# decoder layer: self-attention, latent cross-attention and LoRA feed-forward over sixteen batches

A Trainium2 kernel in raw Bass, and a series of changes to it. Each change is traced through the code, then its result is given.

The layer runs over eight pairs of batches in bodies 0 to 8, of which bodies 1 to 6 form a hardware loop that covers two bodies a round; a prologue does the first steps of pair 0. The sync, tensor, scalar and vector engines walk the same table STEPS, group by group, so one body mixes self-attention of pair i + 1, cross-attention scores of batches 2i - 1 and 2i, the maxima of batches 2i and 2i + 1, and the end of pair i - 1. The tensor engine writes small results into the two banks mi_ps, as BANK assigns them, and uses separate banks for scores, maxima and sums; the scalar and vector engines read them out. The sync queue loads weights and inputs and spreads the latents and maxima, while gpsimd adds up exponentials and computes the inverse deviations. Semaphores alone order the engines: `due` turns a count for one body into the count of the current loop round.

## The inputs

The reference program's inputs, by name, type and shape:

~~~text
x: float32 [16, 56, 512]
ctx_4096: float32 [16, 1500, 512]
L0_attn_wq: float32 [512, 512]
L0_attn_wk: float32 [512, 128]
L0_attn_wv: float32 [512, 128]
L0_attn_wo: float32 [512, 512]
L0_xattn_Wq_d: float32 [512, 64]
L0_xattn_W_qk: float32 [64, 512]
L0_xattn_Wkv_d: float32 [512, 32]
L0_xattn_Wv_u: float32 [32, 512]
L0_ffn_gate: float32 [8, 16]
L0_ffn_kernel: float32 [512, 512]
L0_ffn_bias: float32 [512]
L0_ffn_lora_A: float32 [16, 32, 512]
L0_ffn_lora_B: float32 [16, 512, 32]
L0_ffn_lora_A_shared: float32 [32, 512]
L0_ffn_lora_B_shared: float32 [512, 32]
~~~

## The kernel

This version passes the check below. Parts that the changes do not touch are left out, as marked.

~~~python
from contextlib import ExitStack
import concourse.bass as bass
from concourse import mybir
F32 = mybir.dt.float32
F32R = mybir.dt.float32r
ALU = mybir.AluOpType
ACT = mybir.ActivationFunctionType
AX = mybir.AxisListType
B, S, D = 16, 56, 512
PAIRS = B // 2
SLOT = 64
CH = D // 128
G, R, HD = 8, 4, 16
H, L = 16, 32
LQ = D // 8
NK = 1500
KT = NK // 4
KC = 125
KG = KT // KC
HN = H * S
HALF = HN // 2
ROWT = HN // 128
KP = NK // 3
PIECES = ROWT * 3
RANK, NL = 32, 16
EPS = 1e-5
NEG = -1e30
PR = 8
STB = 3
GROUPS = 2 * KG
ADDS = 4 * KG - 1
LOOP_BODIES = 2
FIRST_LOOPED, LAST_LOOPED = 1, 6
IDENT_MADE, MASKS_MADE, PADS_MADE, ALL_MADE = 2, 6, 12, 14
PIECES_IN = [3, 3, 3, 3, 0, 0, 0, 3, 3, 0, 3, 0]
STEPS = [
    [("Ah", "a"), ("M", 1), ("A", "a"), ("M", 1), ("L0", "n"), ("N0", "n")],
    [("CT", "a"), ("T1", "n"), ("M", 2)],
    [("K", "n"), ("M", 1), ("Qh", "n"), ("M", 1), ("Q1", "n"), ("M", 2)],
    [("S0", "n"), ("M", 1), ("S1", "n"), ("S2", "n"), ("S3", "n"), ("SM0", "n"), ("SM1", "n")],
    [("MT", "m"), ("SE0", "n"), ("Ah", "b"), ("A", "b"), ("SE1", "n"), ("SN0", "n")],
    [("CT", "b"), ("SN1", "n")],
    [("V", "n"), ("P0", "n"), ("M", 1), ("P1", "n"), ("P2", "n"), ("P3", "n"), ("XC", "f"), ("M", 2)],
    [("O1", "n"), ("M", 1), ("Y", "f"), ("M", 1)],
    [("DN", "f"), ("M", 1), ("Wh", "n"), ("M", 2), ("W1", "n"), ("M", 1), ("DT", "f"), ("N1", "n")],
    [("YT", "f"), ("T2", "n"), ("CQ", "n"), ("M", 1)],
    [("N2", "f"), ("H0", "n"), ("M", 1), ("T3", "f"), ("H1", "n"), ("F1", "f"), ("M", 1), ("H2", "n")],
    [("MT", "o"), ("H3", "n"), ("Fh", "f"), ("F2", "f")],
]
BANK = {"Ah": (0, 1), "A": (0, 1), "Qh": 1, "Wh": 0, "Fh": 0, "T1": 0, "CT": (0, 1), "K": 0,
        "Q1": 1, "S0": 0, "S1": 1, "S2": 0, "S3": 1, "MT": 1,
        "V": 1, "P0": 0, "P1": 1, "P2": 0, "P3": 1, "O1": 0, "Y": 1, "W1": 0, "DN": 1, "DT": 1, "YT": 1,
        "T2": 0, "CQ": 0, "T3": 0, "H0": 1, "H1": 1, "F1": 0, "F2": 0, "H2": 0, "H3": 1}
def steps_of(i, g):
    done = sum(PIECES_IN[g // GROUPS * GROUPS:g + 1])
    done += sum(w for h in range(g // GROUPS * GROUPS, g) for name, w in STEPS[h] if name == "M")
    for name, w in STEPS[g]:
        if name == "M":
            if 2 * i + g // GROUPS < B:
                yield name, range(done, done + w)
            done += w
            continue
        n = {"n": i + 1, "f": i - 1, "a": 2 * i + 1, "b": 2 * i + 2, "m": 2 * i, "o": 2 * i + 1}[w]
        if 0 <= n < (PAIRS if w in "nf" else B):
            yield name, n
def pieces_within(g):
    done = sum(PIECES_IN[g // GROUPS * GROUPS:g])
    done += sum(w for h in range(g // GROUPS * GROUPS, g) for name, w in STEPS[h] if name == "M")
    return range(done, done + PIECES_IN[g])
def decoder_layer(nc, x, ctx_t, wq, wk, wv, wo, wq_d, w_qk, wkv_d, wv_u, gate_t, kern, bias,
                  lora_a, lora_b, lora_as, lora_bs, out):
    with ExitStack() as stack:
        rates = {}
        def sb(name, shape, dt=F32):
            return stack.enter_context(nc.sbuf_tensor(name, shape, dt))
        def bank(name):
            return stack.enter_context(nc.psum_tensor(name, [128, 512], F32))
        def sem(name, per_pair):
            s = stack.enter_context(nc.semaphore(name))
            rates[s.name] = per_pair * LOOP_BODIES
            return s
# ... lines 82 to 142 left out
        a_eff = nc.dram_tensor("a_eff", [PAIRS, D, RANK], F32).ap()
        b_eff = nc.dram_tensor("b_eff", [PAIRS, RANK, D], F32).ap()
# ... lines 145 to 207 left out
        def step_bank(name, n):
            b = BANK[name]
            return mi_ps[b[n % 2] if isinstance(b, tuple) else b]
        def lora_bank(q):
            return [*st_ps, *mx_ps, pv_ps][q % 6]
        block = stack.enter_context(nc.Block())
        def counter(at):
            def due(s, count):
                assert count > 0
                return count if at[0] is None else at[0] * rates[s.name] + count
            return due
        def run_bodies(eng, at, body):
            body(0)
            with eng.Fori(0, (LAST_LOOPED - FIRST_LOOPED + 1) // LOOP_BODIES) as rnd:
                at[0] = rnd
                for i in range(FIRST_LOOPED, FIRST_LOOPED + LOOP_BODIES):
                    body(i)
                at[0] = None
            for i in range(LAST_LOOPED + 1, PAIRS + 1):
                body(i)
        @block.sync
        def _(sp):
# ... lines 230 to 232 left out
            def pair_index(n):
                return n if at[0] is None else at[0] * LOOP_BODIES + n
            def batch_index(b):
                return b if at[0] is None else at[0] * (2 * LOOP_BODIES) + b
            def load_x(n):
                if n >= 2:
                    sp.wait_ge(ln[1], due(ln[1], 4 * (n - 2) + 1))
                for h in range(2):
                    dma(x_sb[h * SLOT:h * SLOT + S, n % 2, :], x[pair_index(n), h]).then_inc(x_in[n % 2], 16)
            def load_ctx(b):
                if b >= 2:
                    sp.wait_ge(ps["A"], due(ps["A"], b - 1))
                dma(ctx_sb[:, b % 2, :, :],
                    ctx_t[batch_index(b)].rearrange("(p c) k -> p c k", c=CH)).then_inc(ctx_in[b % 2], 16)
            def load_ab(n):
                dma(a_sb[:, :, 0:RANK],
                    a_eff[pair_index(n)].rearrange("(c p) r -> p c r", p=128)).then_inc(ab_in, 16)
                dma(b_sb[0:RANK, :], b_eff[pair_index(n)]).then_inc(ab_in, 16)
            def spread_ct(b):
                for part, dst in ((0, 0), (1, L), (0, 2 * L)):
                    if dst == 0:
                        sp.wait_ge(a_hi, due(a_hi, b + 1))
                    if dst == L:
                        sp.wait_ge(a_lo, due(a_lo, b + 1))
                    for t in range(4):
                        dma(c_st[dst:dst + L, b % 4, t * KT:(t + 1) * KT].bitcast(F32),
                            ct_hl[t * L:(t + 1) * L, part, :].bitcast(F32)).then_inc(cst_in[b % 4], 16)
            def spread_m(b):
                sp.wait_ge(mt_sb, due(mt_sb, b + 1))
                for part in range(2):
                    dma(q_st[96 + part:97 + part, b // 2 % 2, b % 2, :].bitcast(F32)
                        .rearrange("a (j p) -> a j p", p=128),
                        m_t[part * ROWT:(part + 1) * ROWT, :]).then_inc(m_in[b % 2], 16)
            def store_y(n):
                sp.wait_ge(f2_sb, due(f2_sb, n + 1))
                for h in range(2):
                    dma(out[pair_index(n), h], x3n[h * SLOT:h * SLOT + S, :]).then_inc(y_out, 16)
            sp.wait_ge(dve_c, due(dve_c, 1))
            load_x(0)
            for c in range(2):
                dma(wq_sb[:, 2 * c:2 * c + 2, :], wq[c * 256:(c + 1) * 256, :].rearrange("(c p) n -> p c n", p=128))\
                    .then_inc(w_attn, 16)
            dma(wk_sb[:, :, :], wk.rearrange("(c p) n -> p c n", p=128)).then_inc(w_attn, 16)
            dma(wv_sb[:, :, :], wv.rearrange("(c p) n -> p c n", p=128)).then_inc(w_attn, 16)
            dma(wkv_sb[:, :, :], wkv_d.rearrange("(p c) n -> p c n", c=CH)).then_inc(w_latent, 16)
            for k in range(2):
                dma(lora_raw[k], (lora_a, lora_b)[k].rearrange("n (e f) r -> (n e) (f r)", e=8)).then_inc(raw_in, 16)
            dma(g8[:, :], gate_t).then_inc(raw_in, 16)
            load_ctx(0)
            dma(wo_sb[:, :, :], wo.rearrange("(r p) n -> p r n", p=128)).then_inc(w_out, 16)
            dma(wqd_sb[:, :, :], wq_d.rearrange("(c p) n -> p c n", p=128)).then_inc(w_cross, 16)
            for k in range(3):
                dma(wqk_sb[0:LQ, :, k, :], w_qk.rearrange("p (h l) -> p h l", l=L)).then_inc(w_cross, 16)
            for t in range(4):
                dma(wvu_sb[t * L:(t + 1) * L, :], wv_u).then_inc(w_cross, 16)
            spread_ct(0)
            sp.wait_ge(lora_ps, due(lora_ps, 8))
            load_ctx(1)
            dma(kern_sb[:, :, :], kern.rearrange("(c p) n -> p c n", p=128)).then_inc(w_ffn, 16)
            sp.wait_ge(pool_c, due(pool_c, PADS_MADE))
            dma(a_sb[:, :, RANK:2 * RANK], lora_as.rearrange("(c p) r -> p c r", p=128)).then_inc(w_ffn, 16)
            dma(b_sb[RANK:2 * RANK, :], lora_bs).then_inc(w_ffn, 16)
            dma(b_sb[2 * RANK:2 * RANK + 1, :], bias).then_inc(y_out, 16)
            sp.wait_ge(eff_out, due(eff_out, 32))
            def body(i):
                if 2 * i + 2 < B:
                    load_x(i + 1)
                    load_ctx(2 * i + 2)
                for g in range(2 * GROUPS):
                    for name, n in steps_of(i, g):
                        if name == "A":
                            spread_ct(n)
                            if n % 2 and n + 2 < B:
                                load_ctx(n + 2)
                        elif name == "MT":
                            spread_m(n)
                        elif name == "Y":
                            load_ab(n)
                        elif name == "F2":
                            store_y(n)
            run_bodies(sp, at, body)
            sp.wait_ge(y_out, due(y_out, 32 * PAIRS + 16))
        @block.tensor
        def _(pe):
# ... lines 317 to 319 left out
            def four_transposes(bank_, src):
                for c in range(4):
                    last = pe.transpose(bank_[:, c * 128:(c + 1) * 128], src[:, c * 128:(c + 1) * 128], ident[:, :])
                return last
            def queries(o, heads):
                for r in heads:
                    for c in range(CH):
                        last = mm(o[:, r * 128:(r + 1) * 128], wq_sb[:, c, r * 128:(r + 1) * 128],
                                  xnt[:, c, :], start=(c == 0), stop=(c == CH - 1))
                return last
            def latents(o, slot, chunks):
                for c in chunks:
                    for t in range(4):
                        last = mm(o[t * L:(t + 1) * L, 0:KT], wkv_sb[:, c, :],
                                  ctx_sb[:, slot, c, t * KT:(t + 1) * KT], start=(c == 0), stop=(c == CH - 1))
                return last
            def step(name, n, i=0, g=0):
# ... lines 337 to 350 left out
                elif name == "V":
                    if n:
                        pe.wait_ge(mt_sb, due(mt_sb, 2 * n - 1))
                    for c in range(CH):
                        last = mm(o[:, 0:128], xnt[:, c, :], wv_sb[:, c, :], start=(c == 0), stop=(c == CH - 1))
# ... lines 356 to 389 left out
                elif name == "Wh":
                    pe.wait_ge(o1_sb, due(o1_sb, n + 1))
                    for r in range(R // 2):
                        mm(o[:, :], qt[:, r, :], wo_sb[:, r, :], start=(r == 0), stop=False)
                    return
                elif name == "W1":
                    for r in range(R // 2, R):
                        last = mm(o[:, :], qt[:, r, :], wo_sb[:, r, :], start=False, stop=(r == R - 1))
                elif name == "T2":
                    pe.wait_ge(ln[1], due(ln[1], 4 * n + 4))
                    last = four_transposes(o, xn)
                elif name == "CQ":
                    pe.wait_ge(t2_sb, due(t2_sb, n + 1))
                    for c in range(CH):
                        last = mm(o[0:LQ, 0:128], wqd_sb[:, c, :], xnt[:, c, :], start=(c == 0), stop=(c == CH - 1))
                elif name in ("H0", "H1", "H2", "H3"):
                    k = int(name[1])
                    if k == 0:
                        pe.wait_ge(cq_sb, due(cq_sb, n + 1))
                    if k == 0 and n >= 2:
                        pe.wait_ge(ln[2], due(ln[2], 5 * n - 9))
                    if k == 1:
                        pe.wait_ge(qh_lo, due(qh_lo, 4 * n + 1))
                    if k == 2 and n >= 2:
                        pe.wait_ge(f1_sb, due(f1_sb, n - 1))
                    if k == 3 and n:
                        pe.wait_ge(mt_sb, due(mt_sb, 2 * n))
                    if k == 3 and n == 0:
                        pe.wait_ge(qh_lo, due(qh_lo, 2))
                    for h in range(4):
                        head = 4 * k + h
                        last = mm(o[0:96, h * 2 * S:(h + 1) * 2 * S], wqk_sb[:, head, :, :].rearrange("p k l -> p (k l)"),
                                  cqt[:, :].rearrange("p (b s) -> p b s", b=2)[:, :, 0:S], start=True, stop=True)
                elif name == "Ah":
                    if n % 2:
                        pe.wait_ge(qh_lo, due(qh_lo, 2 * n + 2))
                    elif n:
                        pe.wait_ge(s1_sb, due(s1_sb, 2 * n + 3))
# ... lines 428 to 430 left out
                elif name == "A":
                    last = latents(o, slot, (2, 3))
                elif name == "CT":
                    pe.wait_ge(a_f, due(a_f, n + 1))
                    for k in range(KG):
                        last = pe.transpose(o[0:KC, k * 128:(k + 1) * 128], ct_f[:, k * KC:(k + 1) * KC], ident[:, :])
                elif name == "MT":
                    if n % 2 == 0 and n + 2 < B:
                        pe.wait_ge(s1_sb, due(s1_sb, 2 * n + 8))
                    if n == B - 2:
                        pe.wait_ge(ct_sb, due(ct_sb, B))
                    if n % 2 and n + 1 < B:
                        pe.wait_ge(qh_lo, due(qh_lo, 2 * n + 4))
                    pe.wait_ge(nm_step, due(nm_step, 3 * n + 3))
                    last = pe.transpose(o[0:2 * ROWT, 0:128],
                                        nm_hl[:, :, :].rearrange("p a j -> p (a j)").bitcast(F32), ident[:, :])
                elif name == "Y":
                    if n >= PAIRS - 2:
                        pe.wait_ge(mt_sb, due(mt_sb, B - PAIRS + 1 + n))
                    pe.wait_ge(ox_sb, due(ox_sb, 4 * n + 4))
                    for h in range(H):
                        t, q = h % 4, h // 4
                        last = mm(o[t * 32:(t + 1) * 32, q * 2 * S:(q + 1) * 2 * S], wvu_sb[:, h * L:(h + 1) * L],
                                  ox[:, h, :, :].rearrange("p b s -> p (b s)"), start=True, stop=True)
                elif name == "DN":
                    pe.wait_ge(yu_sb, due(yu_sb, n + 1))
                    pe.wait_ge(acc_done, due(acc_done, 4 * ADDS * (n + 1)))
                    for t in range(4):
                        last = mm(o[t * L:(t + 1) * L, :], ones[0:KC, :], acc[:, slot, t:H:4, :], start=True, stop=True)
                elif name == "DT":
                    pe.wait_ge(dn_sb, due(dn_sb, n + 1))
                    for q in range(H // 4):
                        last = mm(o[:, q * 4:(q + 1) * 4], den[:, q * 128:(q + 1) * 128], ident[:, 0:128:L],
                                  start=True, stop=True)
                elif name == "YT":
                    pe.wait_ge(r_sb, due(r_sb, n + 1))
                    pe.wait_ge(yu_sb, due(yu_sb, n + 1))
                    last = four_transposes(o, y_t[:, :, :].rearrange("p q s -> p (q s)"))
                elif name == "T3":
                    if n + 2 >= PAIRS:
                        pe.wait_ge(f2_sb, due(f2_sb, n))
                    pe.wait_ge(ln[2], due(ln[2], 5 * n + 5))
                    last = four_transposes(o, x3n)
                elif name == "F1":
                    pe.wait_ge(t3_sb, due(t3_sb, n + 1))
                    pe.wait_ge(ab_in, due(ab_in, 32 * (n + 1)))
                    for c in range(CH):
                        last = mm(o[0:2 * RANK, 0:128], a_sb[:, c, :], xnt[:, c, :],
                                  start=(c == 0), stop=(c == CH - 1))
                elif name == "Fh":
                    if n + 2 < PAIRS:
                        pe.wait_ge(qh_lo, due(qh_lo, 4 * n + 11))
                    pe.wait_ge(f1_sb, due(f1_sb, n + 1))
                    for c in range(CH // 2):
                        mm(o[:, :], xnt[:, c, :], kern_sb[:, c, :], start=(c == 0), stop=False)
                    return
                elif name == "F2":
                    for c in range(CH // 2, CH):
                        mm(o[:, :], xnt[:, c, :], kern_sb[:, c, :], start=False, stop=False)
                    last = mm(o[:, :], ax_t[:, :], b_sb[:, :], start=False, stop=True)
                last.then_inc(ps[name], 1)
            def scores(b, g, t):
                unit = b * 24 + g * 4 + t
                half, k = g // KG, g % KG
                if g == 0 and t == 0:
                    pe.wait_ge(m_in[b % 2], due(m_in[b % 2], 32 * (b // 2 + 1)))
                if unit >= STB:
                    pe.wait_ge(exp_done, due(exp_done, unit - STB + 1))
                mm(st_ps[unit % STB][0:KC, 0:HALF], c_st[:, b % 4, t * KT + k * KC:t * KT + (k + 1) * KC],
                   q_st[:, b // 2 % 2, b % 2, half * HALF:(half + 1) * HALF],
                   start=True, stop=True).then_inc(st_done, 1)
            def sums(b, g):
                half, k = g // KG, g % KG
                pe.wait_ge(exp_done, due(exp_done, b * 24 + g * 4 + 4))
                if g == 0:
                    pe.wait_ge(ct_sb, due(ct_sb, b + 1))
                if k == 0 and b * 2 + half:
                    pe.wait_ge(ox_sb, due(ox_sb, b * 2 + half))
                for t in range(4):
                    unit = b * 24 + g * 4 + t
                    last = mm(pv_ps[t * L:(t + 1) * L, 0:HALF], c_nat[:, b % 4, k, t * L:(t + 1) * L],
                              p_ring[:, unit % PR, :], start=(k == 0), stop=(k == KG - 1))
                last.then_inc(pv_done, 1)
            def maxima(b, p):
                j, k = p // 3, p % 3
                if p == 0:
                    pe.wait_ge(cst_in[b % 4], due(cst_in[b % 4], 16 * 12 * (b // 4 + 1)))
                if k == 0:
                    pe.wait_ge(qh_lo, due(qh_lo, 4 * (b // 2) + ((j + 1) * 128 - 1) // (4 * S) + 1))
                if b * PIECES + p >= 2:
                    pe.wait_ge(red_done, due(red_done, b * PIECES + p - 1))
                mm(mx_ps[(b * PIECES + p) % 2][:, 0:KP], q_st[0:96, b // 2 % 2, b % 2, j * 128:(j + 1) * 128],
                   c_st[0:96, b % 4, k * KP:(k + 1) * KP], start=True, stop=True).then_inc(mx_done, 1)
            def lora_factors():
                pe.wait_ge(raw_in, due(raw_in, 16 * 3))
                pe.wait_ge(dve_c, due(dve_c, 4))
                for q in range(8):
                    if q >= 6:
                        pe.wait_ge(lora_sb, due(lora_sb, q - 5))
                    mm(lora_bank(q)[0:64, :], gkron[:, :, :].rearrange("p i e -> p (i e)"),
                       lora_raw[q // 4][:, q % 4 * 512:(q % 4 + 1) * 512], start=True, stop=True)\
                        .then_inc(lora_ps, 1)
            pe.wait_ge(pool_c, due(pool_c, IDENT_MADE))
            step("T1", 0)
            pe.wait_ge(w_attn, due(w_attn, 16 * 4))
            for name in ("K", "Qh", "Q1", "S0", "S1", "S2", "S3"):
                step(name, 0)
            pe.wait_ge(s1_sb, due(s1_sb, 4))
            step("V", 0)
            lora_factors()
            pe.wait_ge(w_latent, due(w_latent, 16))
            step("Ah", 0)
            step("A", 0)
            step("CT", 0)
            for name in ("P0", "P1", "P2", "P3", "O1"):
                step(name, 0)
            pe.wait_ge(w_out, due(w_out, 16))
            step("Wh", 0)
            step("W1", 0)
            step("T2", 0)
            pe.wait_ge(w_cross, due(w_cross, 16 * 8))
            pe.wait_ge(pool_c, due(pool_c, PADS_MADE))
            for name in ("CQ", "H0", "H1", "H2", "H3"):
                step(name, 0)
            pe.wait_ge(w_ffn, due(w_ffn, 16 * 3))
            pe.wait_ge(y_out, due(y_out, 16))
            pe.wait_ge(lora_sb, due(lora_sb, 8))
            pe.wait_ge(pool_c, due(pool_c, ALL_MADE))
            def body(i):
                for g in range(2 * GROUPS):
                    part, gg = g // GROUPS, g % GROUPS
                    bs, bm = 2 * i - 1 + part, 2 * i + part
                    todo = pieces_within(g) if bm < B else []
                    bl, gl = (bs, gg - 1) if gg else (bs - 1, GROUPS - 1)
                    for t in range(4):
                        if 0 <= bs < B:
                            scores(bs, gg, t)
                        for p in todo[t:t + 1]:
                            maxima(bm, p)
                        if t == 1 and 0 <= bl < B:
                            sums(bl, gl)
                    for name, n in steps_of(i, g):
                        step(name, n, i, g)
            run_bodies(pe, at, body)
        @block.scalar
        def _(act):
            at = [None]
            due = counter(at)
            def copy(dst, src, scale=1.0):
                return act.activation(dst, src, ACT.Copy, scale=scale)
            def step(name, n, i=0, g=0):
                if name == "XC":
                    act.wait_ge(ln[1], due(ln[1], 4 * n + 4))
                    if n + 2 >= PAIRS:
                        act.wait_ge(f2_sb, due(f2_sb, n))
                    copy(x3[:, :], x2_sb[:, n % 2, :]).then_inc(x3_base, 1)
                    return
# ... lines 588 to 609 left out
                elif name[0] == "P":
                    copy(p1t[:, :, int(name[1]), :], o[:, :].rearrange("p (g s) -> p g s", g=4)).then_inc(pt_sb, 1)
                elif name == "O1":
                    copy(qt[:, :, :].rearrange("p r (b s) -> p b r s", b=2),
# ... lines 614 to 633 left out
                elif name == "MT":
                    if n:
                        act.wait_ge(m_in[(n - 1) % 2], due(m_in[(n - 1) % 2], 32 * ((n - 1) // 2 + 1)))
                    copy(m_t[:, :], o[0:2 * ROWT, 0:128]).then_inc(mt_sb, 1)
                elif name == "Y":
                    copy(y_t[:, :, :].rearrange("p q (b s) -> p q b s", b=2)[:, :, :, 0:S],
# ... lines 640 to 642 left out
                elif name == "T3":
                    copy(xnt[:, :, :].rearrange("p c s -> p (c s)"), o[:, :]).then_inc(t3_sb, 1)
                elif name == "F1":
                    copy(ax_t[0:2 * RANK, :], o[0:2 * RANK, 0:128]).then_inc(f1_sb, 1)
            def exponentials(b, g):
                half = g // KG
                for t in range(4):
                    unit = b * 24 + g * 4 + t
                    act.wait_ge(st_done, due(st_done, unit + 1))
                    old = unit - PR
                    if old >= 0:
                        act.wait_ge(pv_done, due(pv_done, old // 4 + 1))
                        act.wait_ge(acc_done, due(acc_done, old // 12 * ADDS + max(old % 12, 1)))
                    act.activation(p_ring[:, unit % PR, :], st_ps[unit % STB][0:KC, 0:HALF], ACT.Exp,
                                   scale=float(L) ** -0.5).then_inc(exp_done, 1)
            def out_of_sums(b, half):
                act.wait_ge(pv_done, due(pv_done, b * 6 + half * KG + KG))
                if b % 2 == 0 and half == 0 and b:
                    act.wait_ge(ps["Y"], due(ps["Y"], b // 2))
                copy(ox[:, half * 8:half * 8 + 8, b % 2, :],
                     pv_ps[:, 0:HALF].rearrange("p (h s) -> p h s", h=8)).then_inc(ox_sb, 1)
            act.wait_ge(dve_c, due(dve_c, 2))
            for name in ("T1", "Q1", "V"):
                step(name, 0)
            for q in range(8):
                act.wait_ge(lora_ps, due(lora_ps, q + 1))
                copy(lora_eff[q // 4][:, q % 4 * 512:(q % 4 + 1) * 512], lora_bank(q)[0:64, :]).then_inc(lora_sb, 1)
            act.wait_ge(lora_sb, due(lora_sb, 8))
            for k, dst in enumerate((a_eff, b_eff)):
                act.dma_start(dst.rearrange("i (e f) r -> (i e) (f r)", e=8), lora_eff[k][:, 0:2048])\
                    .then_inc(eff_out, 16)
            for name in ("SE0", "SE1", "A", "CT", "P0", "P1", "P2", "P3", "O1", "T2", "CQ", "H0", "H1", "H2", "H3"):
                step(name, 0)
            act.wait_ge(eff_out, due(eff_out, 32))
            def body(i):
                for g in range(2 * GROUPS):
                    part, gg = g // GROUPS, g % GROUPS
                    bs = 2 * i - 1 + part
                    if 0 <= bs < B:
                        exponentials(bs, gg)
                    bl, gl = (bs, gg - 1) if gg else (bs - 1, GROUPS - 1)
                    if 0 <= bl < B and gl % KG == KG - 1:
                        out_of_sums(bl, gl // KG)
                    for name, n in steps_of(i, g):
                        step(name, n, i, g)
            run_bodies(act, at, body)
        @block.vector
        def _(ve):
            at = [None]
            due = counter(at)
            def statistics(which, n, src):
                s = ln[which]
                k = (3 * n, 4 * n + 1, 5 * n + 2)[which]
                ve.bn_stats(stats[:, which, 0:6], src).then_inc(s, 1)
                ve.wait_ge(s, due(s, k + 1))
                ve.tensor_copy(stats[:, which, 6:7], eps_col[:, :])
                ve.bn_aggr(mv[:, which, :], stats[:, which, 0:6]).then_inc(s, 1)
            def normalise(which, n, src, dst):
                ve.wait_ge(ln_pow[which], due(ln_pow[which], n + 1))
                ve.tensor_scalar(dst, src, mv[:, which, 0:1], rstd[:, which, 1:2], ALU.subtract, ALU.mult)\
                    .then_inc(ln[which], 1)
            def step(name, n, i=0, g=0):
# ... lines 705 to 708 left out
                slot = n % 2
                if name == "L0":
                    ve.wait_ge(x_in[slot], due(x_in[slot], 32 * (n // 2 + 1)))
                    statistics(0, n, x_sb[:, slot, :])
                elif name == "N0":
                    normalise(0, n, x_sb[:, slot, :], xn[:, :])
                elif name == "N1":
                    normalise(1, n, x2_sb[:, slot, :], xn[:, :])
                elif name == "N2":
                    normalise(2, n, x3[:, :], x3n[:, :])
                elif name in ("SM0", "SM1"):
                    softmax(n, int(name[2]))
                elif name in ("SN0", "SN1"):
                    softmax_end(n, int(name[2]))
                if name not in BANK:
                    return
                o = step_bank(name, n)
                if name in ("K", "S0", "S1", "S2", "S3", "W1", "H0", "H1", "H2", "H3", "DT", "YT", "F2"):
                    ve.wait_ge(ps[name], due(ps[name], n + 1))
                if name == "K":
                    for b in range(2):
                        k = o[:, b * SLOT:b * SLOT + S].unsqueeze(1).to_broadcast([128, G, S])
                        ve.tensor_tensor(khat[:, b, :, :], k, gmask[:, :].unsqueeze(2).to_broadcast([128, G, S]),
                                         ALU.mult).then_inc(k_sb, 1)
                elif name in ("S0", "S1", "S2", "S3"):
                    r = int(name[1])
                    ve.tensor_tensor(p1[:, r * G:(r + 1) * G, 0:S], o[:, 0:G * S].rearrange("p (g k) -> p g k", g=G),
                                     cmask[:, :].unsqueeze(1).to_broadcast([128, G, S]), ALU.add)\
                        .then_inc(s1_sb, 1)
                elif name == "W1":
                    if n >= 2:
                        ve.wait_ge(x3_base, due(x3_base, n - 1))
                    ve.tensor_tensor(x2_sb[:, slot, :], o[:, :], x_sb[:, slot, :], ALU.add).then_inc(ln[1], 1)
                    ve.wait_ge(ln[1], due(ln[1], 4 * n + 1))
                    statistics(1, n, x2_sb[:, slot, :])
                elif name[0] == "H":
                    k = int(name[1])
                    ve.wait_ge(qh_hi, due(qh_hi, 4 * n + k + 1))
                    for b in range(2):
                        q = q_st[64:96, slot, b, k * 4 * S:(k + 1) * 4 * S].rearrange("p (h s) -> p h s", h=4)
                        last = ve.tensor_tensor(q, o[64:96, 0:448].rearrange("p (h b s) -> p b h s", b=2, s=S)[:, b],
                                                q.bitcast(F32), ALU.subtract)
                    last.then_inc(qh_lo, 1)
                elif name == "A":
                    if n:
# ... lines 754 to 771 left out
                elif name == "F2":
                    ve.tensor_tensor(x3n[:, :], o[:, :], x3[:, :], ALU.add).then_inc(f2_sb, 1)
            def softmax(n, k):
                rows = p1[:, k * 2 * G:(k + 1) * 2 * G, 0:S]
                most = sm[:, 0, k * 2 * G:(k + 1) * 2 * G]
                ve.wait_ge(s1_sb, due(s1_sb, 4 * n + 2 * k + 2))
                ve.tensor_reduce(most, rows, AX.X, ALU.max).then_inc(soft, 1)
                ve.wait_ge(soft, due(soft, 4 * n + 2 * k + 1))
                ve.tensor_tensor(rows, rows, most.unsqueeze(2).to_broadcast([128, 2 * G, S]), ALU.subtract)\
                    .then_inc(soft, 1)
            def softmax_end(n, k):
                rows = p1[:, k * 2 * G:(k + 1) * 2 * G, 0:S]
                total, inverse = (sm[:, j, k * 2 * G:(k + 1) * 2 * G] for j in (1, 2))
                ve.wait_ge(soft_e, due(soft_e, 2 * n + k + 1))
                ve.tensor_reduce(total, rows, AX.X, ALU.add).then_inc(soft_n, 1)
                ve.wait_ge(soft_n, due(soft_n, 6 * n + 3 * k + 1))
                ve.reciprocal(inverse, total).then_inc(soft_n, 1)
                ve.wait_ge(soft_n, due(soft_n, 6 * n + 3 * k + 2))
                ve.tensor_tensor(rows, rows, inverse.unsqueeze(2).to_broadcast([128, 2 * G, S]), ALU.mult)\
                    .then_inc(soft_n, 1)
            def add_up_last():
                b = B - 1
                ve.wait_ge(acc_done, due(acc_done, 2 * b * ADDS))
                for half in range(2):
                    dst = acc[:, b // 2 % 2, half * 8:(half + 1) * 8, b % 2 * SLOT:b % 2 * SLOT + S]
                    for k in range(1, ADDS + 1):
                        unit = (b * 2 + half) * 12 + k
                        ve.wait_ge(exp_done, due(exp_done, unit + 1))
                        if k == 1:
                            first = p_ring[:, (unit - 1) % PR, :].rearrange("p (h s) -> p h s", s=S)
                        else:
                            ve.wait_ge(acc_done, due(acc_done, (b * 2 + half) * ADDS + k - 1))
                            first = dst
                        ve.tensor_tensor(dst, first, p_ring[:, unit % PR, :].rearrange("p (h s) -> p h s", s=S),
                                         ALU.add).then_inc(acc_done, 1)
            def reduce_piece(b, p):
                unit = b * PIECES + p
                ve.wait_ge(mx_done, due(mx_done, unit + 1))
                ve.tensor_reduce(mx_p[:, p:p + 1], mx_ps[unit % 2][:, 0:KP], AX.X, ALU.max).then_inc(red_done, 1)
                if p == PIECES - 1:
                    negated_maxima(b)
            def negated_maxima(b):
                ve.wait_ge(red_done, due(red_done, (b + 1) * PIECES))
                ve.tensor_reduce(nm[:, :], mx_p[:, :].rearrange("p (j k) -> p j k", k=3), AX.X, ALU.max, negate=True)\
                    .then_inc(nm_step, 1)
                ve.wait_ge(nm_step, due(nm_step, 3 * b + 1))
                if b:
                    ve.wait_ge(ps["MT"], due(ps["MT"], b))
                ve.tensor_copy(nm_hl[:, 0, :], nm[:, :]).then_inc(nm_step, 1)
                ve.wait_ge(nm_step, due(nm_step, 3 * b + 2))
                ve.tensor_tensor(nm_hl[:, 1, :], nm[:, :], nm_hl[:, 0, :].bitcast(F32), ALU.subtract)\
                    .then_inc(nm_step, 1)
# ... lines 824 to 826 left out
            ve.memset(minus_half[:, :], -0.5).then_inc(dve_c, 1)
            step("L0", 0)
            step("N0", 0)
            ve.wait_ge(pool_c, due(pool_c, IDENT_MADE))
            ve.tensor_reduce(gmask[:, :], ident[:, :].rearrange("p (g d) -> p g d", d=HD), AX.X, ALU.add)
# ... lines 832 to 835 left out
            ve.wait_ge(pool_c, due(pool_c, MASKS_MADE))
            for name in ("S0", "S1", "S2", "S3"):
                step(name, 0)
            ve.wait_ge(raw_in, due(raw_in, 16 * 3))
            ve.tensor_tensor(gkron[:, :, :], g8[:, :].unsqueeze(2).to_broadcast([128, PAIRS, 8]),
                             e8[:, :].unsqueeze(1).to_broadcast([128, PAIRS, 8]), ALU.mult).then_inc(dve_c, 1)
            for name in ("SM0", "SM1", "SN0", "SN1", "A"):
                step(name, 0)
            for name in ("W1", "N1", "H0", "H1", "H2", "H3"):
                step(name, 0)
            def body(i):
                if i == PAIRS:
                    add_up_last()
                for g in range(2 * GROUPS):
                    part, gg = g // GROUPS, g % GROUPS
                    bm = 2 * i + part
                    if bm < B:
                        for p in pieces_within(g):
                            reduce_piece(bm, p)
                    for name, n in steps_of(i, g):
                        step(name, n, i, g)
            run_bodies(ve, at, body)
        @block.gpsimd
        def _(po):
            at = [None]
            due = counter(at)
            def add_up(b, half, since=1, until=ADDS):
                if 0 <= b < B:
                    base = (b * 2 + half) * ADDS
                    dst = acc[:, b // 2 % 2, half * 8:(half + 1) * 8, b % 2 * SLOT:b % 2 * SLOT + S]
                for k in range(since, until + 1):
                    if 0 <= b < B:
                        unit = (b * 2 + half) * 12 + k
                        po.wait_ge(exp_done, due(exp_done, unit + 1))
                        if k == 1:
                            first = p_ring[:, (unit - 1) % PR, :].rearrange("p (h s) -> p h s", s=S)
                        else:
                            po.wait_ge(acc_done, due(acc_done, base + k - 1))
                            first = dst
                        po.tensor_tensor(dst, first, p_ring[:, unit % PR, :].rearrange("p (h s) -> p h s", s=S), ALU.add).then_inc(acc_done, 1)
            def power(which, n):
                if not 0 <= n < PAIRS:
                    return
                po.wait_ge(ln[which], due(ln[which], (3 * n + 2, 4 * n + 3, 5 * n + 4)[which]))
                po.tensor_tensor(rstd[:, which, 0:1], mv[:, which, 1:2], eps_col[:, :], ALU.add)\
                    .then_inc(ln_eps[which], 1)
                po.wait_ge(ln_eps[which], due(ln_eps[which], n + 1))
                po.tensor_tensor(rstd[:, which, 1:2], rstd[:, which, 0:1], minus_half[:, :], ALU.pow)\
                    .then_inc(ln_pow[which], 1)
            made = [0]
            def make(instruction):
                made[0] += 1
                instruction.then_inc(pool_c, 1)
                po.wait_ge(pool_c, due(pool_c, made[0]))
# ... lines 890 to 893 left out
            po.wait_ge(dve_c, due(dve_c, 2))
            power(0, 0)
            make(po.memset(cmask[:, :], 0.0))
            for h in range(2):
# ... lines 898 to 904 left out
            make(po.memset(cqt[64:96, :], 0.0))
            make(po.memset(wqk_sb[64:96, :, :, :], 0.0))
            make(po.memset(ax_t[64:96, :], 1.0))
            make(po.memset(b_sb[64:96, :], 0.0))
            assert made[0] == PADS_MADE
            make(po.memset(c_st[96:98, :, :].bitcast(F32), 1.0))
            power(1, 0)
            po.wait_ge(eff_out, due(eff_out, 32))
            make(po.memset(acc[:, :, :, :], 1.0))
            assert made[0] == ALL_MADE
            def body(i):
                power(0, i + 1)
                if i < PAIRS:
                    for half in range(2):
                        add_up(2 * i - 1, half)
                add_up(2 * i, 0)
                power(1, i + 1)
                add_up(2 * i, 1, until=3)
                power(2, i - 1)
                add_up(2 * i, 1, since=4)
            run_bodies(po, at, body)
def kernel(**inputs):
    import numpy as np
    import concourse.bacc as bacc
    from concourse.bass_utils import run_bass_kernel_spmd
    a = {k: np.asarray(v) for k, v in inputs.items()}
    arrays = {
        "x": a["x"].reshape(PAIRS, 2, S, D),
        "ctx_t": a["ctx_4096"].transpose(0, 2, 1),
        "wq": a["L0_attn_wq"].reshape(D, G, R, HD).transpose(0, 2, 1, 3).reshape(D, D),
        "wk": a["L0_attn_wk"],
        "wv": a["L0_attn_wv"],
        "wo": a["L0_attn_wo"].reshape(G, R, HD, D).transpose(1, 0, 2, 3).reshape(D, D),
        "wq_d": a["L0_xattn_Wq_d"],
        "w_qk": a["L0_xattn_W_qk"],
        "wkv_d": a["L0_xattn_Wkv_d"],
        "wv_u": a["L0_xattn_Wv_u"],
        "gate_t": np.repeat(a["L0_ffn_gate"].transpose(1, 0), 8, axis=0),
        "kern": a["L0_ffn_kernel"],
        "bias": a["L0_ffn_bias"].reshape(1, D),
        "lora_a": a["L0_ffn_lora_A"].transpose(0, 2, 1),
        "lora_b": a["L0_ffn_lora_B"].transpose(0, 2, 1),
        "lora_as": a["L0_ffn_lora_A_shared"].transpose(1, 0),
        "lora_bs": a["L0_ffn_lora_B_shared"].transpose(1, 0),
    }
    nc = bacc.Bacc("TRN2", target_bir_lowering=False, num_devices=1, dynamic_dma_scratch_size=1024)
    ins, feed = {}, {}
    for name, value in arrays.items():
        value = np.ascontiguousarray(value)
        feed[f"in_{name}"] = value
        ins[name] = nc.dram_tensor(f"in_{name}", value.shape, mybir.dt.from_np(value.dtype), kind="ExternalInput").ap()
    out = nc.dram_tensor("out_y", (PAIRS, 2, S, D), F32, kind="ExternalOutput").ap()
    decoder_layer(nc, **ins, out=out)
    result = run_bass_kernel_spmd(nc, [feed], core_ids=[0])
    return result.results[0]["out_y"].reshape(B, S, D)
~~~

## The check

Each version is built for the chip and then run in the instruction-level simulator with its race detector on. The run must end, and the outputs must be finite and agree with the reference within bounds. A version can fail by a data race (a PSUM bank conflict among them), a semaphore race, a deadlock, NaN or inf, wrong values, a read of memory that it has not written, or a refusal by the build. The simulator fills memory that was never written with NaN and refuses most reads of bytes that still belong to an earlier tile.

## Change 1, to the kernel above

~~~diff
--- before.py
+++ after.py
@@ -538,7 +538,7 @@
             pe.wait_ge(s1_sb, due(s1_sb, 4))
             step("V", 0)
             lora_factors()
-            pe.wait_ge(w_latent, due(w_latent, 16))
+            pe.wait_ge(w_cross, due(w_cross, 16))
             step("Ah", 0)
             step("A", 0)
             step("CT", 0)
~~~

The change makes the tensor engine wait for 16 on w_cross, in place of 16 on w_latent, before the first Ah. Two things are to be checked: whether wkv_sb has landed before latents reads it, and whether a count of 16 on w_cross, which eight transfers raise, stands for a definite finished transfer.

The load of wkv_sb raises w_latent by 16, and latents reads `wkv_sb[:, c, :]`. Ahead of Ah the tensor engine now asks w_cross, which other loads raise. They are queued after wkv_sb's, but the Trainium skill, page "DMA: Bandwidth & Descriptors", says that a transfer's 16 are increments of up to sixteen DMA engines, each ordered only behind that engine's own writes. With eight transfers outstanding, two quick engines can bring 2 * 8 = 16 while another has brought nothing, so this wait alone does not cover wkv_sb. But lora_factors has already waited for 48 on raw_in, raised by three loads queued behind wkv_sb's, and each engine's increments land after its earlier writes, so the read is covered all the same.

The eight are one load of wqd_sb, three of wqk_sb and four of wvu_sb, queued with no wait between them, 128 in all. A threshold of 16 can be met by the first of them, by the last, or by a mixture, so it stands for no definite transfer. That is a semaphore race. The wait precedes the first latents matmul on the tensor queue, so this fault is met before latents reads wkv_sb.

Verdict: it fails with a semaphore race.

Result: the version failed with a semaphore race.

~~~text
SemaphoreRace: PE (I-407) waits for semaphore $108 w_cross >= 16, which can be met by SP (I-65) (incremented it to 16) and also by SP (I-72) (incremented it to 128): on hardware the wait may pass after either.
~~~

## Change 2, to the kernel above

~~~diff
--- before.py
+++ after.py
@@ -34,23 +34,23 @@
 IDENT_MADE, MASKS_MADE, PADS_MADE, ALL_MADE = 2, 6, 12, 14
 PIECES_IN = [3, 3, 3, 3, 0, 0, 0, 3, 3, 0, 3, 0]
 STEPS = [
-    [("Ah", "a"), ("M", 1), ("A", "a"), ("M", 1), ("L0", "n"), ("N0", "n")],
-    [("CT", "a"), ("T1", "n"), ("M", 2)],
+    [("Ah", "a"), ("M", 1), ("A", "a"), ("M", 1), ("L0", "n")],
+    [("CT", "a"), ("N0", "n"), ("T1", "n"), ("M", 2)],
     [("K", "n"), ("M", 1), ("Qh", "n"), ("M", 1), ("Q1", "n"), ("M", 2)],
-    [("S0", "n"), ("M", 1), ("S1", "n"), ("S2", "n"), ("S3", "n"), ("SM0", "n"), ("SM1", "n")],
+    [("S0", "n"), ("M", 1), ("S1", "n"), ("S2", "n"), ("S3", "n"), ("NM", "m"), ("SM0", "n"), ("SM1", "n")],
     [("MT", "m"), ("SE0", "n"), ("Ah", "b"), ("A", "b"), ("SE1", "n"), ("SN0", "n")],
     [("CT", "b"), ("SN1", "n")],
     [("V", "n"), ("P0", "n"), ("M", 1), ("P1", "n"), ("P2", "n"), ("P3", "n"), ("XC", "f"), ("M", 2)],
     [("O1", "n"), ("M", 1), ("Y", "f"), ("M", 1)],
     [("DN", "f"), ("M", 1), ("Wh", "n"), ("M", 2), ("W1", "n"), ("M", 1), ("DT", "f"), ("N1", "n")],
-    [("YT", "f"), ("T2", "n"), ("CQ", "n"), ("M", 1)],
-    [("N2", "f"), ("H0", "n"), ("M", 1), ("T3", "f"), ("H1", "n"), ("F1", "f"), ("M", 1), ("H2", "n")],
-    [("MT", "o"), ("H3", "n"), ("Fh", "f"), ("F2", "f")],
+    [("YT", "f"), ("T2", "n"), ("M", 1), ("CQ", "n"), ("H0", "n")],
+    [("N2", "f"), ("H1", "n"), ("M", 1), ("T3", "f"), ("M", 1), ("NM", "o"), ("F1", "f")],
+    [("MT", "o"), ("H2", "n"), ("Fh", "f"), ("H3", "n"), ("F2", "f")],
 ]
-BANK = {"Ah": (0, 1), "A": (0, 1), "Qh": 1, "Wh": 0, "Fh": 0, "T1": 0, "CT": (0, 1), "K": 0,
-        "Q1": 1, "S0": 0, "S1": 1, "S2": 0, "S3": 1, "MT": 1,
-        "V": 1, "P0": 0, "P1": 1, "P2": 0, "P3": 1, "O1": 0, "Y": 1, "W1": 0, "DN": 1, "DT": 1, "YT": 1,
-        "T2": 0, "CQ": 0, "T3": 0, "H0": 1, "H1": 1, "F1": 0, "F2": 0, "H2": 0, "H3": 1}
+BANK = {"Ah": (1, 0), "A": (1, 0), "CT": (1, 0), "MT": (0, 1), "T1": 1, "K": 1, "Qh": 0, "Q1": 0,
+        "S0": 1, "S1": 0, "S2": 1, "S3": 0, "V": 0, "P0": 1, "P1": 0, "P2": 1, "P3": 0, "O1": 0, "Y": 1,
+        "DN": 1, "Wh": 0, "W1": 0, "DT": 1, "YT": 1, "T2": 0, "CQ": 0, "H0": 1, "H1": 1, "T3": 0,
+        "F1": 0, "H2": 0, "Fh": 1, "F2": 1, "H3": 0}
 def steps_of(i, g):
     done = sum(PIECES_IN[g // GROUPS * GROUPS:g + 1])
     done += sum(w for h in range(g // GROUPS * GROUPS, g) for name, w in STEPS[h] if name == "M")
@@ -412,10 +412,8 @@
                         pe.wait_ge(qh_lo, due(qh_lo, 4 * n + 1))
                     if k == 2 and n >= 2:
                         pe.wait_ge(f1_sb, due(f1_sb, n - 1))
-                    if k == 3 and n:
-                        pe.wait_ge(mt_sb, due(mt_sb, 2 * n))
-                    if k == 3 and n == 0:
-                        pe.wait_ge(qh_lo, due(qh_lo, 2))
+                    if k == 3:
+                        pe.wait_ge(qh_lo, due(qh_lo, 4 * n + 3))
                     for h in range(4):
                         head = 4 * k + h
                         last = mm(o[0:96, h * 2 * S:(h + 1) * 2 * S], wqk_sb[:, head, :, :].rearrange("p k l -> p (k l)"),
@@ -445,8 +443,8 @@
                     last = pe.transpose(o[0:2 * ROWT, 0:128],
                                         nm_hl[:, :, :].rearrange("p a j -> p (a j)").bitcast(F32), ident[:, :])
                 elif name == "Y":
-                    if n >= PAIRS - 2:
-                        pe.wait_ge(mt_sb, due(mt_sb, B - PAIRS + 1 + n))
+                    if n + 2 >= PAIRS:
+                        pe.wait_ge(f2_sb, due(f2_sb, n))
                     pe.wait_ge(ox_sb, due(ox_sb, 4 * n + 4))
                     for h in range(H):
                         t, q = h % 4, h // 4
@@ -478,8 +476,8 @@
                         last = mm(o[0:2 * RANK, 0:128], a_sb[:, c, :], xnt[:, c, :],
                                   start=(c == 0), stop=(c == CH - 1))
                 elif name == "Fh":
-                    if n + 2 < PAIRS:
-                        pe.wait_ge(qh_lo, due(qh_lo, 4 * n + 11))
+                    if 2 * n + 3 < B:
+                        pe.wait_ge(mt_sb, due(mt_sb, 2 * n + 4))
                     pe.wait_ge(f1_sb, due(f1_sb, n + 1))
                     for c in range(CH // 2):
                         mm(o[:, :], xnt[:, c, :], kern_sb[:, c, :], start=(c == 0), stop=False)
@@ -716,6 +714,8 @@
                     normalise(1, n, x2_sb[:, slot, :], xn[:, :])
                 elif name == "N2":
                     normalise(2, n, x3[:, :], x3n[:, :])
+                elif name == "NM":
+                    negated_maxima(n)
                 elif name in ("SM0", "SM1"):
                     softmax(n, int(name[2]))
                 elif name in ("SN0", "SN1"):
@@ -808,8 +808,6 @@
                 unit = b * PIECES + p
                 ve.wait_ge(mx_done, due(mx_done, unit + 1))
                 ve.tensor_reduce(mx_p[:, p:p + 1], mx_ps[unit % 2][:, 0:KP], AX.X, ALU.max).then_inc(red_done, 1)
-                if p == PIECES - 1:
-                    negated_maxima(b)
             def negated_maxima(b):
                 ve.wait_ge(red_done, due(red_done, (b + 1) * PIECES))
                 ve.tensor_reduce(nm[:, :], mx_p[:, :].rearrange("p (j k) -> p j k", k=3), AX.X, ALU.max, negate=True)\
~~~

The change reorders STEPS, reassigns most entries of BANK, makes negated_maxima a step of its own called NM, and rewrites the waits before H3, Y and Fh. Two things are to be checked: whether every step that writes a mi_ps bank starts after the previous tenant of that bank was read, and whether NM runs after all of its batch's pieces and before mx_p is overwritten.

Ah, A, CT, the even MT and T1 to P3 have inverted BANK entries, so those chains trade banks whole. New neighbours arise elsewhere. In a body O1 follows P3 and Y follows P2; scores of group 7 have by then waited for a group 7 exponential, which the scalar queue, a strict FIFO, runs behind its P copies. H3 follows H2 and waits for `4 * n + 3` on qh_lo, H2's count. The odd Ah still follows H3 and waits for `2 * n + 2` on qh_lo, H3's count. Up to body(7) Fh of pair i - 1 follows MT of batch 2i + 1 on bank 1 and waits for 2i + 2 on mt_sb; in body(8) it follows YT, read before the F1 that it waits for. In the last two pairs Y follows F2 and waits for n on f2_sb. T3 of pair 6 follows MT of batch 14; scores of batch 14, in group 6, needed m_in at 256, which spread_m feeds after that copy. T3 of pair 7 follows F1 of pair 6, for whose copy Fh of pair 6 waited.

Each half still counts 21 pieces. They end in group 3 or 10, ahead of NM, which waits for `(b + 1) * PIECES` on red_done. The next pieces start in group 6 or the next body, behind NM's nm_step wait, so mx_p is intact when read.

Verdict: it passes the check.

Result: the version passed the check.

## Change 3, on top of change 2

~~~diff
--- before.py
+++ after.py
@@ -465,8 +465,8 @@
                     pe.wait_ge(yu_sb, due(yu_sb, n + 1))
                     last = four_transposes(o, y_t[:, :, :].rearrange("p q s -> p (q s)"))
                 elif name == "T3":
-                    if n + 2 >= PAIRS:
-                        pe.wait_ge(f2_sb, due(f2_sb, n))
+                    if n + 2 == PAIRS:
+                        pe.wait_ge(mt_sb, due(mt_sb, B - 1))
                     pe.wait_ge(ln[2], due(ln[2], 5 * n + 5))
                     last = four_transposes(o, x3n)
                 elif name == "F1":
~~~

The change replaces T3's wait on f2_sb in the last two pairs by a wait for B - 1 on mt_sb in the second-to-last pair alone. Two things are to be checked: whether that count covers the scalar copy out of the bank T3 then overwrites, and whether the last pair's T3 finds its bank and x3n ready without the f2_sb wait.

The scalar copy of MT for batch b brings mt_sb to b + 1, so B - 1 = 15 stands for batch 14. MT has banks (0, 1), so batch 14 sits in bank 0, in group 4 of body(7). T3 of pair 6 comes in group 10 of that body, also on bank 0. The bank 0 steps between them, V to CQ, would belong to pair 8 and are not yielded. The count therefore covers exactly the copy out of the bank that T3 overwrites. That copy needs m_in of batch 13, which spread_m feeds in body(6), so it does not depend on T3.

T3 of pair 7 comes in body(8). There H2 and H3 of body(7) and Ah and MT of body(8) name pair 8 or batches from 16 up, so bank 0's last tenant is F1 of pair 6, and Fh of pair 6 has waited for 7 on f1_sb. The wait for 40 on ln[2] is met by N2's write of x3n for pair 7. F2 uses bank 1, and Y, ahead of T3 in bodies 7 and 8, still waits for 6 and 7 on f2_sb.

Verdict: it passes the check.

Result: the version passed the check.

## Change 4, to the kernel above

~~~diff
--- before.py
+++ after.py
@@ -844,8 +844,6 @@
             for name in ("W1", "N1", "H0", "H1", "H2", "H3"):
                 step(name, 0)
             def body(i):
-                if i == PAIRS:
-                    add_up_last()
                 for g in range(2 * GROUPS):
                     part, gg = g // GROUPS, g % GROUPS
                     bm = 2 * i + part
@@ -859,11 +857,11 @@
         def _(po):
             at = [None]
             due = counter(at)
-            def add_up(b, half, since=1, until=ADDS):
+            def add_up(b, half):
                 if 0 <= b < B:
                     base = (b * 2 + half) * ADDS
                     dst = acc[:, b // 2 % 2, half * 8:(half + 1) * 8, b % 2 * SLOT:b % 2 * SLOT + S]
-                for k in range(since, until + 1):
+                for k in range(1, ADDS + 1):
                     if 0 <= b < B:
                         unit = (b * 2 + half) * 12 + k
                         po.wait_ge(exp_done, due(exp_done, unit + 1))
@@ -908,20 +906,18 @@
             make(po.memset(b_sb[64:96, :], 0.0))
             assert made[0] == PADS_MADE
             make(po.memset(c_st[96:98, :, :].bitcast(F32), 1.0))
-            power(1, 0)
             po.wait_ge(eff_out, due(eff_out, 32))
             make(po.memset(acc[:, :, :, :], 1.0))
             assert made[0] == ALL_MADE
+            power(1, 0)
             def body(i):
                 power(0, i + 1)
-                if i < PAIRS:
-                    for half in range(2):
-                        add_up(2 * i - 1, half)
+                for half in range(2):
+                    add_up(2 * i - 1, half)
                 add_up(2 * i, 0)
                 power(1, i + 1)
-                add_up(2 * i, 1, until=3)
                 power(2, i - 1)
-                add_up(2 * i, 1, since=4)
+                add_up(2 * i, 1)
             run_bodies(po, at, body)
 def kernel(**inputs):
     import numpy as np
~~~

The change gives the last batch's sums to gpsimd instead of add_up_last, runs power(2, i - 1) before the whole second-half add_up, and moves power(1, 0) behind the eff_out wait and the acc memset. Two things are to be checked: whether power(2, i - 1) can finish before exponentials needs acc_done from that half, and whether eff_out reaches 32 without needing power(1, 0).

ADDS is 11. In body(i) power(2, i - 1) waits for `5 * n + 4` on ln[2], reached behind YT of pair i - 1 in group 9. DN, ahead of YT, needs 44 * i on acc_done: the adds through batch 2i - 1, which gpsimd issues earlier. Exponentials of batch 2i fill groups 6 to 11, and unit u of 24 asks for the add of unit u - 8. Units 0 to 7 thus ask for adds of batch 2i - 1, if any, and units 8 to 19, through group 10, for first-half adds; gpsimd issues both ahead of this power. Units 20 to 23, in group 11, are the first to ask for a second-half add, so power finishes first. In body(8) add_up covers batch 15, making 16 * 22 = 352, DN's count for pair 7; batch 16 fails `0 <= b < B`.

eff_out receives 16 from each of two scalar stores, behind 8 on lora_sb. Those copies need lora_factors, which waits on raw_in, dve_c and lora_sb. power(1, 0) waits for 3 on ln[1], which starts at W1, later than lora_factors on the tensor queue. So eff_out reaches 32 without it, and W1 then releases it.

Verdict: it passes the check.

Result: the version passed the check.

## Change 5, to the kernel above

~~~diff
--- before.py
+++ after.py
@@ -279,7 +279,7 @@
                 dma(lora_raw[k], (lora_a, lora_b)[k].rearrange("n (e f) r -> (n e) (f r)", e=8)).then_inc(raw_in, 16)
             dma(g8[:, :], gate_t).then_inc(raw_in, 16)
             load_ctx(0)
-            dma(wo_sb[:, :, :], wo.rearrange("(r p) n -> p r n", p=128)).then_inc(w_out, 16)
+            dma(wo_sb[:, :, :], wo.rearrange("(r p) n -> p r n", p=128)).then_inc(w_attn, 16)
             dma(wqd_sb[:, :, :], wq_d.rearrange("(c p) n -> p c n", p=128)).then_inc(w_cross, 16)
             for k in range(3):
                 dma(wqk_sb[0:LQ, :, k, :], w_qk.rearrange("p (h l) -> p h l", l=L)).then_inc(w_cross, 16)
~~~

The change makes the load of wo_sb raise w_attn where it raised w_out. Two things are to be checked: whether a count of 16 * 4 on w_attn still means that wq_sb, wk_sb and wv_sb have all landed, and whether the tensor engine's wait for 16 on w_out before Wh is met by some transfer.

w_attn is raised by two loads of wq_sb, one of wk_sb and one of wv_sb, 4 * 16 = 64, and now by the load of wo_sb too, 80 in all. Between wv_sb and wo_sb the sync queue meets no wait, since load_ctx(0) skips its own, so all five can be in flight together. The tensor engine still asks for 64 before K. The four attention loads can give it, but so can the second half of wq_sb, wk_sb, wv_sb and wo_sb, with the first half of wq_sb still under way. The Trainium skill, page "DMA: Bandwidth & Descriptors", warns that a shared semaphore's count can be filled by a later transfer's increments. The count no longer names a set of loads, which is a semaphore race, and queries can read wq_sb too early.

The wait for 16 on w_out before Wh stays, but the load that raised w_out now raises w_attn, so the sync list leaves w_out at 0. That second fault would hang the tensor engine. It stands behind K, V, lora_factors and O1 on the queue, so the wait on w_attn is met first.

Verdict: it fails with a semaphore race.

Result: the version failed with a semaphore race.

~~~text
SemaphoreRace: PE (I-356) waits for semaphore $105 w_attn >= 64, which can be met by SP (I-55) (incremented it to 16), SP (I-56) (incremented it to 32), SP (I-57) (incremented it to 48), SP (I-58) (incremented it to 64) and also by SP (I-56) (incremented it to 32), SP (I-57) (incremented it to 48), SP (I-58) (incremented it to 64), SP (I-64) (incremented it to 80): on hardware the wait may pass after either.
~~~
